# Paired one-hot compares, wider mask merges, reordered table loads, and new PSUM banks and finer handshakes for the top MLP

A Trainium2 kernel in raw Bass, reviewed for correctness before it was run.

## The reference

~~~python
import numpy as np
import jax
import jax.numpy as jnp
def _softmax(x, axis=-1):
    return jax.nn.softmax(x, axis=axis)
def _gelu(x):
    return jax.nn.gelu(x, approximate=True)
def _silu(x):
    return jax.nn.silu(x)
def _sigmoid(x):
    return jax.nn.sigmoid(x)
def _layernorm(x, axis=-1, eps=1e-05):
    m = jnp.mean(x, axis=axis, keepdims=True)
    v = jnp.var(x, axis=axis, keepdims=True)
    return (x - m) / jnp.sqrt(v + eps)
def _scatter_add(tgt, idx, src, axis=0):
    return tgt.at[idx].add(src)
def _segment_sum(src, seg, n):
    return jax.ops.segment_sum(src, seg, n)
kernel_name = 'mk_dlrm_tower_d1_rec_r8_eea472'
def setup_inputs(seed: int=0):
    np.random.seed(seed)
    _w = jnp.asarray
    def _rec_inputs():
        import jax
        import jax.numpy as jnp
        _tk = jax.random.key(seed)
        ids = jnp.stack([jax.random.randint(jax.random.fold_in(_tk, 200 + f), (512,), 0, v, jnp.int32) for f, v in enumerate([125000, 1000, 1000, 1000, 1250, 1000, 12500, 1000, 12500, 1250, 1250, 1250, 12500, 12500, 12500, 12500, 1000, 1250, 1000, 1000, 1000, 12500, 1000, 12500, 1250, 1250])], axis=1)
        tbl_0 = 0.05 * jax.random.normal(jax.random.fold_in(_tk, 500 + 0), (125000, 128), jnp.float32)
        tbl_1 = 0.05 * jax.random.normal(jax.random.fold_in(_tk, 500 + 1), (1000, 128), jnp.float32)
        tbl_2 = 0.05 * jax.random.normal(jax.random.fold_in(_tk, 500 + 2), (1000, 128), jnp.float32)
        tbl_3 = 0.05 * jax.random.normal(jax.random.fold_in(_tk, 500 + 3), (1000, 128), jnp.float32)
        tbl_4 = 0.05 * jax.random.normal(jax.random.fold_in(_tk, 500 + 4), (1250, 128), jnp.float32)
        tbl_5 = 0.05 * jax.random.normal(jax.random.fold_in(_tk, 500 + 5), (1000, 128), jnp.float32)
        tbl_6 = 0.05 * jax.random.normal(jax.random.fold_in(_tk, 500 + 6), (12500, 128), jnp.float32)
        tbl_7 = 0.05 * jax.random.normal(jax.random.fold_in(_tk, 500 + 7), (1000, 128), jnp.float32)
        tbl_8 = 0.05 * jax.random.normal(jax.random.fold_in(_tk, 500 + 8), (12500, 128), jnp.float32)
        tbl_9 = 0.05 * jax.random.normal(jax.random.fold_in(_tk, 500 + 9), (1250, 128), jnp.float32)
        tbl_10 = 0.05 * jax.random.normal(jax.random.fold_in(_tk, 500 + 10), (1250, 128), jnp.float32)
        tbl_11 = 0.05 * jax.random.normal(jax.random.fold_in(_tk, 500 + 11), (1250, 128), jnp.float32)
        tbl_12 = 0.05 * jax.random.normal(jax.random.fold_in(_tk, 500 + 12), (12500, 128), jnp.float32)
        tbl_13 = 0.05 * jax.random.normal(jax.random.fold_in(_tk, 500 + 13), (12500, 128), jnp.float32)
        tbl_14 = 0.05 * jax.random.normal(jax.random.fold_in(_tk, 500 + 14), (12500, 128), jnp.float32)
        tbl_15 = 0.05 * jax.random.normal(jax.random.fold_in(_tk, 500 + 15), (12500, 128), jnp.float32)
        tbl_16 = 0.05 * jax.random.normal(jax.random.fold_in(_tk, 500 + 16), (1000, 128), jnp.float32)
        tbl_17 = 0.05 * jax.random.normal(jax.random.fold_in(_tk, 500 + 17), (1250, 128), jnp.float32)
        tbl_18 = 0.05 * jax.random.normal(jax.random.fold_in(_tk, 500 + 18), (1000, 128), jnp.float32)
        tbl_19 = 0.05 * jax.random.normal(jax.random.fold_in(_tk, 500 + 19), (1000, 128), jnp.float32)
        tbl_20 = 0.05 * jax.random.normal(jax.random.fold_in(_tk, 500 + 20), (1000, 128), jnp.float32)
        tbl_21 = 0.05 * jax.random.normal(jax.random.fold_in(_tk, 500 + 21), (12500, 128), jnp.float32)
        tbl_22 = 0.05 * jax.random.normal(jax.random.fold_in(_tk, 500 + 22), (1000, 128), jnp.float32)
        tbl_23 = 0.05 * jax.random.normal(jax.random.fold_in(_tk, 500 + 23), (12500, 128), jnp.float32)
        tbl_24 = 0.05 * jax.random.normal(jax.random.fold_in(_tk, 500 + 24), (1250, 128), jnp.float32)
        tbl_25 = 0.05 * jax.random.normal(jax.random.fold_in(_tk, 500 + 25), (1250, 128), jnp.float32)
        _rk = jax.random.fold_in(_tk, 7)
        r_bottom_output = -0.000520686 + 1.00062 * jax.random.normal(jax.random.fold_in(_rk, 101), (512, 128), jnp.float32)
        W_top1 = 0.0456912 * jax.random.normal(jax.random.fold_in(_tk, 801), (479, 512), jnp.float32)
        W_top2 = 0.0441942 * jax.random.normal(jax.random.fold_in(_tk, 802), (512, 256), jnp.float32)
        W_top3 = 0.0625 * jax.random.normal(jax.random.fold_in(_tk, 803), (256, 1), jnp.float32)
        b_top1 = jnp.zeros((512,), jnp.float32)
        b_top2 = jnp.zeros((256,), jnp.float32)
        return (r_bottom_output, ids, tbl_0, tbl_1, tbl_2, tbl_3, tbl_4, tbl_5, tbl_6, tbl_7, tbl_8, tbl_9, tbl_10, tbl_11, tbl_12, tbl_13, tbl_14, tbl_15, tbl_16, tbl_17, tbl_18, tbl_19, tbl_20, tbl_21, tbl_22, tbl_23, tbl_24, tbl_25, W_top1, b_top1, W_top2, b_top2, W_top3)
    r_bottom_output, ids, tbl_0, tbl_1, tbl_2, tbl_3, tbl_4, tbl_5, tbl_6, tbl_7, tbl_8, tbl_9, tbl_10, tbl_11, tbl_12, tbl_13, tbl_14, tbl_15, tbl_16, tbl_17, tbl_18, tbl_19, tbl_20, tbl_21, tbl_22, tbl_23, tbl_24, tbl_25, W_top1, b_top1, W_top2, b_top2, W_top3 = _rec_inputs()
    def _L0_rec_setup():
        import jax, jax.numpy as jnp
        import numpy as np
        NUM_FEATURES = 27
        _TRIU_I, _TRIU_J = np.triu_indices(NUM_FEATURES, k=1)
        key = jax.random.key(seed)
        k1, k2 = jax.random.split(key)
        bottom_output = jax.random.normal(k1, (2048, 128), dtype=jnp.float32)
        embeddings = jax.random.normal(k2, (2048, 26, 128), dtype=jnp.float32)
        return {'bottom_output': bottom_output, 'embeddings': embeddings}
    _L0_rec_all = _L0_rec_setup()
    _L0_rec_in = {k: v for k, v in _L0_rec_all.items() if k in ()}
    del _L0_rec_all
    return {'r_bottom_output': r_bottom_output, 'ids': ids, 'tbl_0': tbl_0, 'tbl_1': tbl_1, 'tbl_2': tbl_2, 'tbl_3': tbl_3, 'tbl_4': tbl_4, 'tbl_5': tbl_5, 'tbl_6': tbl_6, 'tbl_7': tbl_7, 'tbl_8': tbl_8, 'tbl_9': tbl_9, 'tbl_10': tbl_10, 'tbl_11': tbl_11, 'tbl_12': tbl_12, 'tbl_13': tbl_13, 'tbl_14': tbl_14, 'tbl_15': tbl_15, 'tbl_16': tbl_16, 'tbl_17': tbl_17, 'tbl_18': tbl_18, 'tbl_19': tbl_19, 'tbl_20': tbl_20, 'tbl_21': tbl_21, 'tbl_22': tbl_22, 'tbl_23': tbl_23, 'tbl_24': tbl_24, 'tbl_25': tbl_25, 'W_top1': W_top1, 'b_top1': b_top1, 'W_top2': W_top2, 'b_top2': b_top2, 'W_top3': W_top3}
def reference(r_bottom_output, ids, tbl_0, tbl_1, tbl_2, tbl_3, tbl_4, tbl_5, tbl_6, tbl_7, tbl_8, tbl_9, tbl_10, tbl_11, tbl_12, tbl_13, tbl_14, tbl_15, tbl_16, tbl_17, tbl_18, tbl_19, tbl_20, tbl_21, tbl_22, tbl_23, tbl_24, tbl_25, W_top1, b_top1, W_top2, b_top2, W_top3):
    import jax
    import jax.numpy as jnp
    def _L0_rec_ref(bottom_output, embeddings):
        import jax, jax.numpy as jnp
        import numpy as np
        NUM_FEATURES = 27
        _TRIU_I, _TRIU_J = np.triu_indices(NUM_FEATURES, k=1)
        all_emb = jnp.concatenate([bottom_output[:, None, :], embeddings], axis=1)
        gram = jnp.einsum('bfd,bgd->bfg', all_emb, all_emb)
        return gram[:, _TRIU_I, _TRIU_J]
    e = jnp.stack([tbl_0[ids[:, 0]], tbl_1[ids[:, 1]], tbl_2[ids[:, 2]], tbl_3[ids[:, 3]], tbl_4[ids[:, 4]], tbl_5[ids[:, 5]], tbl_6[ids[:, 6]], tbl_7[ids[:, 7]], tbl_8[ids[:, 8]], tbl_9[ids[:, 9]], tbl_10[ids[:, 10]], tbl_11[ids[:, 11]], tbl_12[ids[:, 12]], tbl_13[ids[:, 13]], tbl_14[ids[:, 14]], tbl_15[ids[:, 15]], tbl_16[ids[:, 16]], tbl_17[ids[:, 17]], tbl_18[ids[:, 18]], tbl_19[ids[:, 19]], tbl_20[ids[:, 20]], tbl_21[ids[:, 21]], tbl_22[ids[:, 22]], tbl_23[ids[:, 23]], tbl_24[ids[:, 24]], tbl_25[ids[:, 25]]], axis=1)
    z = _L0_rec_ref(r_bottom_output, e)
    z = z.reshape(z.shape[0], -1)
    h = jnp.concatenate([z, r_bottom_output], axis=1)
    h = jnp.maximum(h @ W_top1 + b_top1, 0.0)
    h = jnp.maximum(h @ W_top2 + b_top2, 0.0)
    y = h @ W_top3
    return y
_drawn_inputs = setup_inputs
def setup_inputs(seed=0):
    import zlib
    import numpy as np
    out = dict(_drawn_inputs(seed))
    spreads = {'b_top1': (0.0, 0.1), 'b_top2': (0.0, 0.1)}
    factors = {}
    for name, (base, spread) in spreads.items():
        noise = np.random.default_rng([zlib.crc32(name.encode()), seed]).standard_normal(out[name].shape)
        drawn = base * np.exp(spread * noise) if base else spread * noise
        out[name] = jnp.asarray(drawn.astype(out[name].dtype))
    for name, factor in factors.items():
        out[name] = (out[name] * factor).astype(out[name].dtype)
    return out
~~~

## The kernel before

This version passed the check below.

~~~python
import concourse.bass as bass
from concourse import mybir
from contextlib import ExitStack
P = 128
B = 512
T = B // P
D = 128
NF = 27
FP = 32
NJ = 4
Q = P // NJ
HALF = NF // 2 + 1
NBLK = 3
H1, H2 = 512, 256
C1, C2 = H1 // P, H2 // P
ONEHOT = [1, 2, 3, 5, 7, 16, 18]
GATHER = [f for f in range(26) if f not in ONEHOT]
NO = len(ONEHOT)
NG = len(GATHER)
NT = NG + 1
CUT = NBLK * 4
TURN_SLOTS = [*range(CUT), *range(HALF, HALF + NT - CUT)]
HOT_SLOTS = [CUT, CUT + 1, NF - 1, *range(HALF + NT - CUT, NF - 1)]
SLOTS = [None] * NF
for _n, _s in enumerate(TURN_SLOTS):
    SLOTS[_s] = 0 if _n == 0 else GATHER[_n - 1] + 1
for _n, _s in enumerate(HOT_SLOTS):
    SLOTS[_s] = ONEHOT[_n] + 1
ROWS = [*range(NF), CUT, CUT + 1, NF - 1, CUT + 1, NF - 1]
OR = 8
OP = 125
TB = 4
_CUTS = [0, TB, 2 * TB, CUT, CUT + TB, *range(CUT + 2 * TB, NT - 1, TB), NT - 1, NT]
BATCHES = list(zip(_CUTS[:-1], _CUTS[1:]))
NBT = len(BATCHES)
NBANK = 2
NTBL = 3
FIRST = 4
WARM = 10
GH = 8
PARTS = [[*range(0, Q + 1, GH)] for _ in range(T)]
PARTS[-1].insert(-1, Q - GH // 2)
PARTS = [list(zip(p[:-1], p[1:])) for p in PARTS]
def parts_before(t):
    return sum(len(p) for p in PARTS[:t])
def steps():
    hot = [("hot", i) for i in range(NO)]
    turn = [[("turn", t, n) for n in range(NBT)] for t in range(T)]
    out = hot[:2]
    for n, x in enumerate(hot[2:]):
        out += turn[0][n:n + 1] + [x]
    out += turn[0][NO - 2:]
    for t in range(T - 1):
        gram = [("gram", t, h) for h in range(len(PARTS[t]))]
        l1, l2, l3 = ([(layer, t)] for layer in ("l1", "l2", "l3"))
        nxt = turn[t + 1]
        if t == 0:
            out += nxt[:1] + gram[:1] + nxt[1:2] + gram[1:] + nxt[2:4] + l1 + nxt[4:5] + l2 + nxt[5:] + l3
        else:
            out += gram[:2] + nxt[:1] + gram[2:] + nxt[1:3] + l1 + nxt[3:4] + l2 + nxt[4:] + l3
    t = T - 1
    return out + [("gram", t, h) for h in range(len(PARTS[t]))] + [("l1", t), ("l2", t), ("l3", t)]
STEPS = steps()
TURNS = [x for x in STEPS if x[0] == "turn"]
TAKERS = ["act" if x[1] == 0 or x[2] % 2 == 0 else "dve" for x in TURNS]
def column(s, row):
    if row < NF:
        c = s if s < row < s + HALF else s + HALF
        return c if c != row else None
    if row < NF + 3:
        return s if ROWS[row] == NF - 1 else s + HALF
    if s == 0:
        return CUT
    return CUT + 1 if s == 1 and ROWS[row] == NF - 1 else None
def pair_place():
    places = []
    for a in range(4):
        for b in range(NBLK):
            for row in range(FP):
                c = column(4 * b + a, row)
                if c is not None:
                    i, j = sorted((SLOTS[ROWS[row]], SLOTS[c]))
                    places.append((FP * a + row, b, i * NF - i * (i + 1) // 2 + j - i - 1))
    return places
def tower(nc, bottom, ids, ids_t, tbls, w1p, w1b, b1, w2, b2, w3, out):
    fp32, fp32r, bf16, i32 = (mybir.dt.float32, mybir.dt.float32r, mybir.dt.bfloat16, mybir.dt.int32)
    ALU = mybir.AluOpType
    ACT = mybir.ActivationFunctionType
    ctx = ExitStack()
    with ctx:
        def sb(name, shape, dt=fp32):
            return ctx.enter_context(nc.sbuf_tensor(name, shape, dt))
        def ps(name, shape):
            return ctx.enter_context(nc.psum_tensor(name, shape, fp32))
        def sem(name):
            return ctx.enter_context(nc.semaphore(name))
        ident = sb("ident", [P, P])
        ids_sb = sb("ids_sb", [P, T, 26], i32)
        emb = sb("emb", [P, T, NG + 1, D])
        embT = sb("embT", [P, T, Q, NJ, FP])
        z_sb = sb("z_sb", [P, 2, 2, NBLK + 1, NJ, Q])
        place_i = sb("place_i", [P, NBLK + 1, NJ, GH], i32)
        far = sb("far", [P, NBLK, NJ, GH])
        row_no = sb("row_no", [P, NJ, GH])
        main_row = sb("main_row", [P, 1])
        other = sb("other", [P, NBLK, NJ, GH], i32)
        corner = sb("corner", [P, NJ, GH], i32)
        w1p_sb = sb("w1p_sb", [P, NBLK, H1])
        w1b_sb = sb("w1b_sb", [P, H1])
        w2_sb = sb("w2_sb", [P, C1, H2])
        w3_sb = sb("w3_sb", [P, C2])
        b1_sb = sb("b1_sb", [P, C1])
        b2_sb = sb("b2_sb", [P, C2])
        h1_sb = sb("h1_sb", [P, C1, P])
        h2_sb = sb("h2_sb", [P, C2, P])
        y_sb = sb("y_sb", [1, B])
        warm_sb = sb("warm_sb", [P, B], bf16)
        row_i = sb("row_i", [P, OR], i32)
        row_f = sb("row_f", [P, OR])
        tbl_sb = sb("tbl_sb", [P, NTBL, OR, D])
        upper_sb = sb("upper_sb", [P, 2, OR, D], fp32r)
        lower_sb = sb("lower_sb", [P, 2, OR, D], fp32r)
        ids_bc = sb("ids_bc", [P, NTBL, B], i32)
        hot = sb("hot", [P, 2, OR, B], fp32r)
        turn_ps = [ps(f"turn_ps{i}", [P, TB * P]) for i in range(NBANK)]
        gram_ps = [ps(f"gram_ps{i}", [P, GH, P]) for i in range(2)]
        low_ps = ps("low_ps", [P, 4, P])
        high_ps = ps("high_ps", [P, 4, P])
        h1_ps = [low_ps[:, 0, :], low_ps[:, 1, :], high_ps[:, 0, :], high_ps[:, 1, :]]
        h2_ps = [low_ps[:, 2, :], high_ps[:, 2, :]]
        y_ps = high_ps[0:1, 3, :]
        ids_in = sem("ids_in")
        bottom_in = sem("bottom_in")
        w1_in, w2_in, w3_in, bias_in = sem("w1_in"), sem("w2_in"), sem("w3_in"), sem("bias_in")
        tbl_in = [sem(f"tbl_in{i}") for i in range(NTBL)]
        first_in = sem("first_in")
        idbc_in = [sem(f"idbc_in{i}") for i in range(NTBL)]
        gathered = [[sem(f"gathered{t}_{n}") for n in range(NBT)] for t in range(T)]
        const_set = sem("const_set")
        ident_zero = sem("ident_zero")
        place_set = sem("place_set")
        row_ready = sem("row_ready")
        upper_ready = sem("upper_ready")
        lower_ready = sem("lower_ready")
        hot_ready = sem("hot_ready")
        warm_ready = sem("warm_ready")
        place_ready = sem("place_ready")
        other_ready = sem("other_ready")
        merged = sem("merged")
        z_ready = sem("z_ready")
        turn_done = sem("turn_done")
        hot_done = sem("hot_done")
        hot_out = sem("hot_out")
        turn_out = {"act": sem("turn_out_act"), "dve": sem("turn_out_dve")}
        gram_done = sem("gram_done")
        gram_out = {"act": sem("gram_out_act"), "dve": sem("gram_out_dve")}
        l1_done, l2_done, l3_done = sem("l1_done"), sem("l2_done"), sem("l3_done")
        h1_act, h1_dve, h2_act, h2_dve = sem("h1_act"), sem("h1_dve"), sem("h2_act"), sem("h2_dve")
        y_out = sem("y_out")
        stored = sem("stored")
        block = ctx.enter_context(nc.Block())
        def wait_turned(eng, u):
            e = TAKERS[u]
            eng.wait_ge(turn_out[e], sum(TAKERS[v] == e for v in range(u + 1)))
        def wait_features(eng, t):
            last = TURNS.index(("turn", t, NBT - 1))
            for e in ("act", "dve"):
                n = sum(TAKERS[v] == e for v in range(last + 1))
                if n:
                    eng.wait_ge(turn_out[e], n)
            if t == 0:
                eng.wait_ge(hot_out, NO)
        def take_turn(eng, copy, x):
            u = TURNS.index(x)
            s0, s1 = BATCHES[x[2]]
            eng.wait_ge(turn_done, u + 1)
            src = turn_ps[u % NBANK][:, 0:(s1 - s0) * P].rearrange("p (s j q) -> p j q s", s=s1 - s0, j=NJ)
            first = TURN_SLOTS[s0]
            dst = embT[:, x[1], :, :, first:first + s1 - s0].rearrange("p q j s -> p j q s")
            copy(dst, src).then_inc(turn_out[TAKERS[u]], 1)
        def hot_bank(i):
            return gram_ps[i % 2][:, 0:TB, :].rearrange("p g c -> p (g c)")
        def take_gram(eng, copy, t, h, quadrants, who):
            n = parts_before(t) + h
            q0, q1 = PARTS[t][h]
            eng.wait_ge(gram_done, n + 1)
            if h == 0 and t >= 2:
                eng.wait_ge(l1_done, 2 * (t - 1))
            for j in quadrants:
                own = gram_ps[q0 // GH % 2][FP * j:FP * (j + 1), q0 % GH:q0 % GH + q1 - q0, FP * j:FP * (j + 1)]\
                    .rearrange("p q (w b a) -> p w b q a", w=2, a=4)
                for a in range(4):
                    nb = NBLK + (a < 2)
                    last = copy(z_sb[FP * a:FP * (a + 1), t % 2, :, 0:nb, j, q0:q1],
                                own[:, :, 0:nb, :, a])
            last.then_inc(gram_out[who], 1)
        def merge(dve, t, m):
            parts = parts_before(t) + sum(q1 <= (m + 1) * GH for _, q1 in PARTS[t])
            for e in ("act", "dve"):
                dve.wait_ge(gram_out[e], parts)
            if t == 0 and m == 0:
                dve.wait_ge(other_ready, 1)
            part = z_sb[:, t % 2, :, :, :, m * GH:(m + 1) * GH]
            nc.vector.copy_predicated(part[:, 0, 0], other[:, 0], part[:, 1, 0]).then_inc(merged, 1)
            nc.vector.copy_predicated(part[:, 0, 1:NBLK], other[:, 1:NBLK], part[:, 1, 1:NBLK])
            dve.wait_ge(merged, t * (Q // GH) + m + 1)
            nc.vector.copy_predicated(part[0:2 * FP, 0, 0], corner[0:2 * FP], part[0:2 * FP, 0, NBLK])\
                .then_inc(z_ready, 1)
        def place_masks(dve):
            dve.wait_ge(place_set, 1)
            for a in range(4):
                quad = slice(FP * a, FP * (a + 1))
                nc.vector.tensor_scalar(far[quad], place_i[quad, 0:NBLK], float(-FP * a - a - HALF // 2), None,
                                        ALU.add).then_inc(place_ready, 1)
                nc.vector.tensor_scalar(row_no[quad], place_i[quad, 0], float(-FP * a), None, ALU.add)\
                    .then_inc(place_ready, 1)
            dve.wait_ge(place_ready, 8)
            nc.vector.tensor_tensor(far[:], far[:], far[:], ALU.mult).then_inc(place_ready, 1)
            nc.vector.tensor_scalar(main_row[:], row_no[:, 0, 0:1], NF + 1.5, None, ALU.is_lt).then_inc(place_ready, 1)
            nc.vector.tensor_scalar(corner[:], row_no[:], NF + 2.5, None, ALU.is_gt)
            dve.wait_ge(place_ready, 10)
            nc.vector.tensor_scalar(other[:], far[:], float((HALF // 2 - 1) ** 2) + 0.5, main_row[:, 0:1],
                                    ALU.is_gt, ALU.mult).then_inc(other_ready, 1)
        def relu(eng, who, out, src, bias):
            if who == "act":
                return nc.scalar.activation(out, src, ACT.Relu, bias=bias)
            return nc.vector.tensor_scalar(out, src, bias, 0.0, ALU.add, ALU.max)
        def layer1_out(eng, who, t):
            first, done = (0, h1_act) if who == "act" else (2, h1_dve)
            if t == 0:
                eng.wait_ge(bias_in, 32)
            eng.wait_ge(l1_done, 2 * t + 1 + (who == "dve"))
            for c in (first, first + 1):
                last = relu(eng, who, h1_sb[:, c, :], h1_ps[c], b1_sb[:, c:c + 1])
            last.then_inc(done, 1)
        def layer2_out(eng, who, t):
            m, done = (0, h2_act) if who == "act" else (1, h2_dve)
            eng.wait_ge(l2_done, 2 * t + 1 + m)
            relu(eng, who, h2_sb[:, m, :], h2_ps[m], b2_sb[:, m:m + 1]).then_inc(done, 1)
        @block.sync
        def _(sp):
            def load_table(i):
                if i >= NTBL:
                    sp.wait_ge(hot_done, i - NTBL + 1)
                sp.dma_start(ids_bc[:, i % NTBL, :], ids_t[ONEHOT[i]:ONEHOT[i] + 1, :].to_broadcast([P, B]))\
                  .then_inc(idbc_in[i % NTBL], 16)
                table = tbls[ONEHOT[i]].rearrange("(p r) d -> p r d", r=OR)
                first = FIRST if i == 0 else 0
                if i == 0:
                    sp.dma_start(tbl_sb[0:OP, 0, 0:first, :], table[:, 0:first, :]).then_inc(first_in, 16)
                sp.dma_start(tbl_sb[0:OP, i % NTBL, first:, :], table[:, first:, :]).then_inc(tbl_in[i % NTBL], 16)
            sp.dma_start(ids_sb[:], ids.rearrange("(p t) f -> p t f", p=P)).then_inc(ids_in, 16)
            load_table(0)
            load_table(1)
            sp.dma_start(emb[:, :, 0, :], bottom.rearrange("(p t) d -> p t d", p=P)).then_inc(bottom_in, 16)
            load_table(2)
            load_table(3) if NTBL > 3 else None
            sp.dma_start(w1p_sb[:], w1p).then_inc(w1_in, 16)
            sp.dma_start(w1b_sb[:], w1b).then_inc(w1_in, 16)
            sp.dma_start(w2_sb[:], w2.rearrange("(k p) n -> p k n", p=P)).then_inc(w2_in, 16)
            with nc.allow_non_contiguous_dma(reason="a few hundred bias and W_top3 values"):
                sp.dma_start(b1_sb[:], b1.rearrange("(c p) -> p c", p=P)).then_inc(bias_in, 16)
                sp.dma_start(b2_sb[:], b2.rearrange("(c p) -> p c", p=P)).then_inc(bias_in, 16)
                sp.dma_start(w3_sb[:], w3.rearrange("(c p) o -> p (c o)", p=P)).then_inc(w3_in, 16)
            for i in range(NTBL, NO):
                load_table(i)
            sp.wait_ge(y_out, T)
            sp.dma_start(out.rearrange("b o -> o b"), y_sb[:]).then_inc(stored, 16)
            sp.wait_ge(stored, 16)
        @block.gpsimd
        def _(pool):
            pool.memset(ident[:], 0.0).then_inc(ident_zero, 1)
            pool.iota(row_i[:], pattern=[[1, OR]], base=0, channel_multiplier=OR).then_inc(const_set, 1)
            pool.iota(place_i[:], pattern=[[-4, NBLK + 1], [0, NJ], [0, GH]], base=0,
                      channel_multiplier=1).then_inc(place_set, 1)
            pool.wait_ge(ident_zero, 1)
            pool.affine_select(out=ident[:], in_=ident[:], compare_op=ALU.not_equal, fill=1.0, base=0,
                               pattern=[[-1, P]], channel_multiplier=1).then_inc(const_set, 1)
            pool.wait_ge(ids_in, 16)
            for t in range(T):
                for n, (s0, s1) in enumerate(BATCHES):
                    for s in range(max(s0, 1), s1):
                        f = GATHER[s - 1]
                        pool.indirect_dma_start(emb[:, t, s, :], None, tbls[f],
                                                bass.IndirectOffsetOnAxis(ids_sb[:, t, f:f + 1], 0))\
                            .then_inc(gathered[t][n], 16)
        @block.scalar
        def _(act):
            def ready_table(i):
                b, a = i % 2, i % NTBL
                if i >= 2:
                    act.wait_ge(hot_done, i - 1)
                    act.wait_ge(lower_ready, i - 1)
                for r in range(0, OR, FIRST):
                    if i == 0 and r == 0:
                        act.wait_ge(first_in, 16)
                    else:
                        act.wait_ge(tbl_in[a], 16 * (i // NTBL + 1))
                    nc.scalar.copy(upper_sb[0:OP, b, r:r + FIRST], tbl_sb[0:OP, a, r:r + FIRST])\
                        .then_inc(upper_ready, 1)
            ready_table(0)
            for x in STEPS:
                if x[0] == "hot" and x[1] + 1 < NO:
                    ready_table(x[1] + 1)
                if x[0] == "hot":
                    i = x[1]
                    act.wait_ge(hot_done, i + 1)
                    for row in [n for n in range(FP) if ROWS[n] == HOT_SLOTS[i]]:
                        last = nc.scalar.copy(embT[:, :, :, :, row].rearrange("p t q j -> p t j q"),
                                              hot_bank(i).rearrange("p (j q t) -> p t j q", t=T, j=NJ))
                    last.then_inc(hot_out, 1)
                elif x[0] == "turn" and TAKERS[TURNS.index(x)] == "act":
                    take_turn(act, nc.scalar.copy, x)
                elif x[0] == "gram":
                    take_gram(act, nc.scalar.copy, x[1], x[2], (2, 3), "act")
                elif x[0] == "l1":
                    layer1_out(act, "act", x[1])
                elif x[0] == "l2":
                    layer2_out(act, "act", x[1])
                elif x[0] == "l3":
                    t = x[1]
                    act.wait_ge(l3_done, t + 1)
                    nc.scalar.copy(y_sb[:].rearrange("o (p t) -> o p t", t=T)[:, :, t], y_ps).then_inc(y_out, 1)
        @block.vector
        def _(dve):
            nc.vector.memset(warm_sb[:], 0.0).then_inc(warm_ready, 1)
            dve.wait_ge(const_set, 2)
            nc.vector.tensor_copy(row_f[:], row_i[:]).then_inc(row_ready, 1)
            dve.wait_ge(row_ready, 1)
            for i in range(NO):
                b, a = i % 2, i % NTBL
                dve.wait_ge(idbc_in[a], 16 * (i // NTBL + 1))
                if i >= 2:
                    dve.wait_ge(hot_done, i - 1)
                for r in range(OR):
                    nc.vector.tensor_scalar(hot[0:OP, b, r, :], ids_bc[0:OP, a, :], row_f[0:OP, r:r + 1],
                                            None, ALU.is_equal).then_inc(hot_ready, 1)
                dve.wait_ge(upper_ready, OR // FIRST * (i + 1))
                nc.vector.tensor_tensor(lower_sb[0:OP, b], tbl_sb[0:OP, a], upper_sb[0:OP, b].bitcast(fp32),
                                        ALU.subtract).then_inc(lower_ready, 1)
            place_masks(dve)
            for x in STEPS:
                if x[0] == "turn" and TAKERS[TURNS.index(x)] == "dve":
                    take_turn(dve, nc.vector.tensor_copy, x)
                elif x[0] == "gram":
                    t = x[1]
                    take_gram(dve, nc.vector.tensor_copy, t, x[2], (0, 1), "dve")
                    if x[2] >= 1 and PARTS[t][x[2]][0] % GH == 0:
                        merge(dve, t, PARTS[t][x[2]][0] // GH - 1)
                    if x[2] == len(PARTS[t]) - 1:
                        merge(dve, t, Q // GH - 1)
                elif x[0] == "l1":
                    layer1_out(dve, "dve", x[1])
                elif x[0] == "l2":
                    layer2_out(dve, "dve", x[1])
        @block.tensor
        def _(pe):
            pe.wait_ge(warm_ready, 1)
            for _ in range(WARM):
                nc.tensor.matmul(turn_ps[0][:], warm_sb[:, 0:P], warm_sb[:], start=True, stop=True)
            def hot_table(i):
                b, bank = i % 2, hot_bank(i)
                if i >= 2:
                    pe.wait_ge(hot_out, i - 1)
                for r in range(OR):
                    if r % FIRST == 0:
                        pe.wait_ge(upper_ready, OR // FIRST * i + r // FIRST + 1)
                    pe.wait_ge(hot_ready, OR * i + r + 1)
                    nc.tensor.matmul(bank, upper_sb[0:OP, b, r, :], hot[0:OP, b, r, :],
                                     start=(r == 0), stop=False)
                pe.wait_ge(lower_ready, i + 1)
                for r in range(OR):
                    last = nc.tensor.matmul(bank, lower_sb[0:OP, b, r, :], hot[0:OP, b, r, :],
                                            start=False, stop=(r == OR - 1))
                last.then_inc(hot_done, 1)
            def transposes(t, n):
                s0, s1 = BATCHES[n]
                u = TURNS.index(("turn", t, n))
                if n == 0 and t == 0:
                    pe.wait_ge(bottom_in, 16)
                    pe.wait_ge(const_set, 2)
                pe.wait_ge(gathered[t][n], 16 * (s1 - max(s0, 1)))
                if u >= NBANK:
                    wait_turned(pe, u - NBANK)
                for s in range(s0, s1):
                    last = nc.tensor.transpose(turn_ps[u % NBANK][:, (s - s0) * P:(s - s0 + 1) * P],
                                               emb[:, t, s, :], ident[:])
                last.then_inc(turn_done, 1)
            def gram(t, h):
                if h == 0:
                    wait_features(pe, t)
                n = parts_before(t) + h
                slot_used = n - 1 if PARTS[t][h][0] % GH == 0 else n - 2
                if slot_used > 0:
                    for who in ("act", "dve"):
                        pe.wait_ge(gram_out[who], slot_used)
                q0, q1 = PARTS[t][h]
                for q in range(q0, q1):
                    own = embT[:, t, q, :, :]
                    moving = bass.AP(own.tensor, own.offset, [own.ap[0], [FP, NJ], [HALF, 2], [1, 16]])
                    last = nc.tensor.matmul(
                        gram_ps[q // GH % 2][:, q % GH, :].rearrange("p (j w s) -> p j w s", j=NJ, w=2),
                        own.rearrange("p j s -> p (j s)"), moving, start=True, stop=True)
                last.then_inc(gram_done, 1)
            def layer1(t):
                if t == 0:
                    pe.wait_ge(w1_in, 32)
                else:
                    pe.wait_ge(y_out, t)
                for c in range(C1):
                    nc.tensor.matmul(h1_ps[c].rearrange("p (j q) -> p j q", j=NJ),
                                     w1b_sb[:, c * P:(c + 1) * P],
                                     embT[:, t, :, :, 0].rearrange("p q j -> p j q"),
                                     start=(c % 2 == 0), stop=False, skip_group_check=True)
                pe.wait_ge(z_ready, Q // GH * (t + 1))
                for c in range(C1):
                    for b in range(NBLK):
                        last = nc.tensor.matmul(h1_ps[c], w1p_sb[:, b, c * P:(c + 1) * P],
                                                z_sb[:, t % 2, 0, b, :, :].rearrange("p j q -> p (j q)"),
                                                start=False, stop=(b == NBLK - 1), skip_group_check=True)
                    if c % 2:
                        last.then_inc(l1_done, 1)
            def layer2(t):
                if t == 0:
                    pe.wait_ge(w2_in, 16)
                pe.wait_ge(h1_act, t + 1)
                for m in range(C2):
                    for c in range(C1):
                        if m == 0 and c == 2:
                            pe.wait_ge(h1_dve, t + 1)
                        last = nc.tensor.matmul(h2_ps[m], w2_sb[:, c, m * P:(m + 1) * P], h1_sb[:, c, :],
                                                start=(c == 0), stop=(c == C1 - 1))
                    last.then_inc(l2_done, 1)
            def layer3(t):
                if t == 0:
                    pe.wait_ge(w3_in, 16)
                pe.wait_ge(h2_act, t + 1)
                pe.wait_ge(h2_dve, t + 1)
                for m in range(C2):
                    last = nc.tensor.matmul(y_ps, w3_sb[:, m:m + 1], h2_sb[:, m, :],
                                            start=(m == 0), stop=(m == C2 - 1))
                last.then_inc(l3_done, 1)
            for x in STEPS:
                if x[0] == "hot":
                    hot_table(x[1])
                elif x[0] == "turn":
                    transposes(x[1], x[2])
                elif x[0] == "gram":
                    gram(x[1], x[2])
                elif x[0] == "l1":
                    layer1(x[1])
                elif x[0] == "l2":
                    layer2(x[1])
                else:
                    layer3(x[1])
_TABLES = [f"tbl_{f}" for f in range(26)]
def kernel(**inputs):
    import numpy as _np
    import concourse.bacc as _bacc
    from concourse import mybir as _mybir
    from concourse.bass_utils import run_bass_kernel_spmd as _run
    nc = _bacc.Bacc("TRN2", target_bir_lowering=False, num_devices=1)
    pairs = NF * (NF - 1) // 2
    w1 = _np.asarray(inputs["W_top1"])
    ids = _np.asarray(inputs["ids"])
    w1_pairs = _np.zeros((P, NBLK, H1), w1.dtype)
    for part, block, row in pair_place():
        w1_pairs[part, block] = w1[row]
    laid = {
        "r_bottom_output": inputs["r_bottom_output"],
        "ids": ids,
        "ids_t": ids.T,
        **{name: inputs[name] for name in _TABLES},
        "w1_pairs": w1_pairs,
        "w1_bottom": w1[pairs:],
        "b_top1": inputs["b_top1"], "W_top2": inputs["W_top2"], "b_top2": inputs["b_top2"],
        "W_top3": inputs["W_top3"],
    }
    arrays, aps = {}, {}
    for name, a in laid.items():
        a = _np.ascontiguousarray(a)
        arrays[f"in_{name}_dram"] = a
        aps[name] = nc.dram_tensor(f"in_{name}_dram", a.shape, _mybir.dt.from_np(a.dtype),
                                   kind="ExternalInput").ap()
    out = nc.dram_tensor("out_0_dram", (B, 1), _mybir.dt.float32, kind="ExternalOutput").ap()
    tower(nc, aps["r_bottom_output"], aps["ids"], aps["ids_t"], [aps[n] for n in _TABLES],
          aps["w1_pairs"], aps["w1_bottom"], aps["b_top1"], aps["W_top2"], aps["b_top2"],
          aps["W_top3"], out)
    r = _run(nc, [arrays], core_ids=[0])
    return r.results[0]["out_0_dram"]
~~~

## The change

The change shortens the critical path of the tower. It builds two one-hot rows per vector instruction by keeping `ids` and `ids - 1` side by side, loads tables as soon as their slot has been consumed, and merges two gram parts at once on the last tile. It also lets layer 2 and layer 3 start on each hidden chunk as it becomes ready. On the last tile it spreads layer 1 over four PSUM banks so that ScalarE and VectorE can drain it chunk by chunk.

~~~diff
--- before.py
+++ after.py
@@ -40,8 +40,10 @@
 GH = 8
 PARTS = [[*range(0, Q + 1, GH)] for _ in range(T)]
 PARTS[-1].insert(-1, Q - GH // 2)
 PARTS = [list(zip(p[:-1], p[1:])) for p in PARTS]
+MERGES = [[[], [(0, 1)], [(1, 2)], [(2, 3), (3, 4)]] for _ in range(T - 1)] + [[[], [(0, 2)], [], [], [(2, 4)]]]
+MG = 2
 def parts_before(t):
     return sum(len(p) for p in PARTS[:t])
 def steps():
     hot = [("hot", i) for i in range(NO)]
@@ -98,14 +100,14 @@
         ids_sb = sb("ids_sb", [P, T, 26], i32)
         emb = sb("emb", [P, T, NG + 1, D])
         embT = sb("embT", [P, T, Q, NJ, FP])
         z_sb = sb("z_sb", [P, 2, 2, NBLK + 1, NJ, Q])
-        place_i = sb("place_i", [P, NBLK + 1, NJ, GH], i32)
-        far = sb("far", [P, NBLK, NJ, GH])
-        row_no = sb("row_no", [P, NJ, GH])
+        place_i = sb("place_i", [P, NBLK + 1, NJ, MG * GH], i32)
+        far = sb("far", [P, NBLK, NJ, MG * GH])
+        row_no = sb("row_no", [P, NJ, MG * GH])
         main_row = sb("main_row", [P, 1])
-        other = sb("other", [P, NBLK, NJ, GH], i32)
-        corner = sb("corner", [P, NJ, GH], i32)
+        other = sb("other", [P, NBLK, NJ, MG * GH], i32)
+        corner = sb("corner", [P, NJ, MG * GH], i32)
         w1p_sb = sb("w1p_sb", [P, NBLK, H1])
         w1b_sb = sb("w1b_sb", [P, H1])
         w2_sb = sb("w2_sb", [P, C1, H2])
         w3_sb = sb("w3_sb", [P, C2])
@@ -119,17 +121,22 @@
         row_f = sb("row_f", [P, OR])
         tbl_sb = sb("tbl_sb", [P, NTBL, OR, D])
         upper_sb = sb("upper_sb", [P, 2, OR, D], fp32r)
         lower_sb = sb("lower_sb", [P, 2, OR, D], fp32r)
-        ids_bc = sb("ids_bc", [P, NTBL, B], i32)
+        ids_bc = sb("ids_bc", [P, NTBL, 2, B], i32)
         hot = sb("hot", [P, 2, OR, B], fp32r)
         turn_ps = [ps(f"turn_ps{i}", [P, TB * P]) for i in range(NBANK)]
         gram_ps = [ps(f"gram_ps{i}", [P, GH, P]) for i in range(2)]
         low_ps = ps("low_ps", [P, 4, P])
         high_ps = ps("high_ps", [P, 4, P])
-        h1_ps = [low_ps[:, 0, :], low_ps[:, 1, :], high_ps[:, 0, :], high_ps[:, 1, :]]
         h2_ps = [low_ps[:, 2, :], high_ps[:, 2, :]]
-        y_ps = high_ps[0:1, 3, :]
+        y_ps = low_ps[0:1, 3, :]
+        h1_banks = [[low_ps, low_ps, high_ps, high_ps]] * (T - 1)
+        h1_banks.append([low_ps, high_ps, *(x[:].rearrange("p (c n) -> p c n", c=4) for x in turn_ps)])
+        def h1_ps(t, c):
+            return h1_banks[t][c][:, h1_banks[t][:c].count(h1_banks[t][c]) if t < T - 1 else 0, :]
+        def h1_taker(t, c):
+            return ("act" if c < C1 // 2 else "dve") if t < T - 1 else ("act", "dve")[c % 2]
         ids_in = sem("ids_in")
         bottom_in = sem("bottom_in")
         w1_in, w2_in, w3_in, bias_in = sem("w1_in"), sem("w2_in"), sem("w3_in"), sem("bias_in")
         tbl_in = [sem(f"tbl_in{i}") for i in range(NTBL)]
@@ -139,8 +146,9 @@
         const_set = sem("const_set")
         ident_zero = sem("ident_zero")
         place_set = sem("place_set")
         row_ready = sem("row_ready")
+        less_ready = sem("less_ready")
         upper_ready = sem("upper_ready")
         lower_ready = sem("lower_ready")
         hot_ready = sem("hot_ready")
         warm_ready = sem("warm_ready")
@@ -154,9 +162,10 @@
         turn_out = {"act": sem("turn_out_act"), "dve": sem("turn_out_dve")}
         gram_done = sem("gram_done")
         gram_out = {"act": sem("gram_out_act"), "dve": sem("gram_out_dve")}
         l1_done, l2_done, l3_done = sem("l1_done"), sem("l2_done"), sem("l3_done")
-        h1_act, h1_dve, h2_act, h2_dve = sem("h1_act"), sem("h1_dve"), sem("h2_act"), sem("h2_dve")
+        h1_ready = {"act": sem("h1_act"), "dve": sem("h1_dve")}
+        h2_act, h2_dve = sem("h2_act"), sem("h2_dve")
         y_out = sem("y_out")
         stored = sem("stored")
         block = ctx.enter_context(nc.Block())
         def wait_turned(eng, u):
@@ -178,35 +187,36 @@
             first = TURN_SLOTS[s0]
             dst = embT[:, x[1], :, :, first:first + s1 - s0].rearrange("p q j s -> p j q s")
             copy(dst, src).then_inc(turn_out[TAKERS[u]], 1)
         def hot_bank(i):
-            return gram_ps[i % 2][:, 0:TB, :].rearrange("p g c -> p (g c)")
+            return gram_ps[(NO - i) % 2][:, 0:TB, :].rearrange("p g c -> p (g c)")
         def take_gram(eng, copy, t, h, quadrants, who):
             n = parts_before(t) + h
             q0, q1 = PARTS[t][h]
             eng.wait_ge(gram_done, n + 1)
             if h == 0 and t >= 2:
-                eng.wait_ge(l1_done, 2 * (t - 1))
+                eng.wait_ge(l1_done, C1 * (t - 1))
             for j in quadrants:
                 own = gram_ps[q0 // GH % 2][FP * j:FP * (j + 1), q0 % GH:q0 % GH + q1 - q0, FP * j:FP * (j + 1)]\
                     .rearrange("p q (w b a) -> p w b q a", w=2, a=4)
                 for a in range(4):
                     nb = NBLK + (a < 2)
                     last = copy(z_sb[FP * a:FP * (a + 1), t % 2, :, 0:nb, j, q0:q1],
                                 own[:, :, 0:nb, :, a])
             last.then_inc(gram_out[who], 1)
-        def merge(dve, t, m):
-            parts = parts_before(t) + sum(q1 <= (m + 1) * GH for _, q1 in PARTS[t])
+        def merge(dve, t, m0, m1):
+            parts = parts_before(t) + sum(q1 <= m1 * GH for _, q1 in PARTS[t])
             for e in ("act", "dve"):
                 dve.wait_ge(gram_out[e], parts)
-            if t == 0 and m == 0:
+            if t == 0 and m0 == 0:
                 dve.wait_ge(other_ready, 1)
-            part = z_sb[:, t % 2, :, :, :, m * GH:(m + 1) * GH]
-            nc.vector.copy_predicated(part[:, 0, 0], other[:, 0], part[:, 1, 0]).then_inc(merged, 1)
-            nc.vector.copy_predicated(part[:, 0, 1:NBLK], other[:, 1:NBLK], part[:, 1, 1:NBLK])
-            dve.wait_ge(merged, t * (Q // GH) + m + 1)
-            nc.vector.copy_predicated(part[0:2 * FP, 0, 0], corner[0:2 * FP], part[0:2 * FP, 0, NBLK])\
-                .then_inc(z_ready, 1)
+            part = z_sb[:, t % 2, :, :, :, m0 * GH:m1 * GH]
+            n = (m1 - m0) * GH
+            nc.vector.copy_predicated(part[:, 0, 0], other[:, 0, :, 0:n], part[:, 1, 0]).then_inc(merged, m1 - m0)
+            nc.vector.copy_predicated(part[:, 0, 1:NBLK], other[:, 1:NBLK, :, 0:n], part[:, 1, 1:NBLK])
+            dve.wait_ge(merged, t * (Q // GH) + m1)
+            nc.vector.copy_predicated(part[0:2 * FP, 0, 0], corner[0:2 * FP, :, 0:n], part[0:2 * FP, 0, NBLK])\
+                .then_inc(z_ready, m1 - m0)
         def place_masks(dve):
             dve.wait_ge(place_set, 1)
             for a in range(4):
                 quad = slice(FP * a, FP * (a + 1))
@@ -225,25 +235,23 @@
             if who == "act":
                 return nc.scalar.activation(out, src, ACT.Relu, bias=bias)
             return nc.vector.tensor_scalar(out, src, bias, 0.0, ALU.add, ALU.max)
         def layer1_out(eng, who, t):
-            first, done = (0, h1_act) if who == "act" else (2, h1_dve)
             if t == 0:
                 eng.wait_ge(bias_in, 32)
-            eng.wait_ge(l1_done, 2 * t + 1 + (who == "dve"))
-            for c in (first, first + 1):
-                last = relu(eng, who, h1_sb[:, c, :], h1_ps[c], b1_sb[:, c:c + 1])
-            last.then_inc(done, 1)
+            for c in [c for c in range(C1) if h1_taker(t, c) == who]:
+                eng.wait_ge(l1_done, C1 * t + (c + 1 if t == T - 1 else c // 2 * 2 + 2))
+                relu(eng, who, h1_sb[:, c, :], h1_ps(t, c), b1_sb[:, c:c + 1]).then_inc(h1_ready[who], 1)
         def layer2_out(eng, who, t):
             m, done = (0, h2_act) if who == "act" else (1, h2_dve)
             eng.wait_ge(l2_done, 2 * t + 1 + m)
             relu(eng, who, h2_sb[:, m, :], h2_ps[m], b2_sb[:, m:m + 1]).then_inc(done, 1)
         @block.sync
         def _(sp):
             def load_table(i):
                 if i >= NTBL:
-                    sp.wait_ge(hot_done, i - NTBL + 1)
-                sp.dma_start(ids_bc[:, i % NTBL, :], ids_t[ONEHOT[i]:ONEHOT[i] + 1, :].to_broadcast([P, B]))\
+                    sp.wait_ge(lower_ready, i - NTBL + 1)
+                sp.dma_start(ids_bc[:, i % NTBL, 0, :], ids_t[ONEHOT[i]:ONEHOT[i] + 1, :].to_broadcast([P, B]))\
                   .then_inc(idbc_in[i % NTBL], 16)
                 table = tbls[ONEHOT[i]].rearrange("(p r) d -> p r d", r=OR)
                 first = FIRST if i == 0 else 0
                 if i == 0:
@@ -253,26 +261,27 @@
             load_table(0)
             load_table(1)
             sp.dma_start(emb[:, :, 0, :], bottom.rearrange("(p t) d -> p t d", p=P)).then_inc(bottom_in, 16)
             load_table(2)
-            load_table(3) if NTBL > 3 else None
+            for i in range(NTBL, NO - 2):
+                load_table(i)
             sp.dma_start(w1p_sb[:], w1p).then_inc(w1_in, 16)
             sp.dma_start(w1b_sb[:], w1b).then_inc(w1_in, 16)
             sp.dma_start(w2_sb[:], w2.rearrange("(k p) n -> p k n", p=P)).then_inc(w2_in, 16)
             with nc.allow_non_contiguous_dma(reason="a few hundred bias and W_top3 values"):
                 sp.dma_start(b1_sb[:], b1.rearrange("(c p) -> p c", p=P)).then_inc(bias_in, 16)
                 sp.dma_start(b2_sb[:], b2.rearrange("(c p) -> p c", p=P)).then_inc(bias_in, 16)
                 sp.dma_start(w3_sb[:], w3.rearrange("(c p) o -> p (c o)", p=P)).then_inc(w3_in, 16)
-            for i in range(NTBL, NO):
+            for i in range(NO - 2, NO):
                 load_table(i)
             sp.wait_ge(y_out, T)
             sp.dma_start(out.rearrange("b o -> o b"), y_sb[:]).then_inc(stored, 16)
             sp.wait_ge(stored, 16)
         @block.gpsimd
         def _(pool):
             pool.memset(ident[:], 0.0).then_inc(ident_zero, 1)
             pool.iota(row_i[:], pattern=[[1, OR]], base=0, channel_multiplier=OR).then_inc(const_set, 1)
-            pool.iota(place_i[:], pattern=[[-4, NBLK + 1], [0, NJ], [0, GH]], base=0,
+            pool.iota(place_i[:], pattern=[[-4, NBLK + 1], [0, NJ], [0, MG * GH]], base=0,
                       channel_multiplier=1).then_inc(place_set, 1)
             pool.wait_ge(ident_zero, 1)
             pool.affine_select(out=ident[:], in_=ident[:], compare_op=ALU.not_equal, fill=1.0, base=0,
                                pattern=[[-1, P]], channel_multiplier=1).then_inc(const_set, 1)
@@ -287,8 +296,13 @@
         @block.scalar
         def _(act):
             def ready_table(i):
                 b, a = i % 2, i % NTBL
+                act.wait_ge(idbc_in[a], 16 * (i // NTBL + 1))
+                if i >= NTBL:
+                    act.wait_ge(hot_ready, OR * (i - NTBL + 1))
+                nc.scalar.activation(ids_bc[0:OP, a, 1, :], ids_bc[0:OP, a, 0, :], ACT.Copy, bias=-1.0)\
+                    .then_inc(less_ready, 1)
                 if i >= 2:
                     act.wait_ge(hot_done, i - 1)
                     act.wait_ge(lower_ready, i - 1)
                 for r in range(0, OR, FIRST):
@@ -304,12 +318,14 @@
                     ready_table(x[1] + 1)
                 if x[0] == "hot":
                     i = x[1]
                     act.wait_ge(hot_done, i + 1)
-                    for row in [n for n in range(FP) if ROWS[n] == HOT_SLOTS[i]]:
-                        last = nc.scalar.copy(embT[:, :, :, :, row].rearrange("p t q j -> p t j q"),
-                                              hot_bank(i).rearrange("p (j q t) -> p t j q", t=T, j=NJ))
-                    last.then_inc(hot_out, 1)
+                    for tiles in ([slice(0, T)] if i < NO - 1 else [slice(0, 1), slice(1, T)]):
+                        for row in [n for n in range(FP) if ROWS[n] == HOT_SLOTS[i]]:
+                            last = nc.scalar.copy(
+                                embT[:, tiles, :, :, row].rearrange("p t q j -> p t j q"),
+                                hot_bank(i).rearrange("p (j q t) -> p t j q", t=T, j=NJ)[:, tiles])
+                        last.then_inc(hot_out, 1)
                 elif x[0] == "turn" and TAKERS[TURNS.index(x)] == "act":
                     take_turn(act, nc.scalar.copy, x)
                 elif x[0] == "gram":
                     take_gram(act, nc.scalar.copy, x[1], x[2], (2, 3), "act")
@@ -331,11 +347,16 @@
                 b, a = i % 2, i % NTBL
                 dve.wait_ge(idbc_in[a], 16 * (i // NTBL + 1))
                 if i >= 2:
                     dve.wait_ge(hot_done, i - 1)
-                for r in range(OR):
-                    nc.vector.tensor_scalar(hot[0:OP, b, r, :], ids_bc[0:OP, a, :], row_f[0:OP, r:r + 1],
+                single = FIRST if i == 0 else 0
+                for r in range(single):
+                    nc.vector.tensor_scalar(hot[0:OP, b, r, :], ids_bc[0:OP, a, 0, :], row_f[0:OP, r:r + 1],
                                             None, ALU.is_equal).then_inc(hot_ready, 1)
+                dve.wait_ge(less_ready, i + 1)
+                for r in range(single, OR, 2):
+                    nc.vector.tensor_scalar(hot[0:OP, b, r:r + 2, :], ids_bc[0:OP, a], row_f[0:OP, r:r + 1],
+                                            None, ALU.is_equal).then_inc(hot_ready, 2)
                 dve.wait_ge(upper_ready, OR // FIRST * (i + 1))
                 nc.vector.tensor_tensor(lower_sb[0:OP, b], tbl_sb[0:OP, a], upper_sb[0:OP, b].bitcast(fp32),
                                         ALU.subtract).then_inc(lower_ready, 1)
             place_masks(dve)
@@ -344,12 +365,10 @@
                     take_turn(dve, nc.vector.tensor_copy, x)
                 elif x[0] == "gram":
                     t = x[1]
                     take_gram(dve, nc.vector.tensor_copy, t, x[2], (0, 1), "dve")
-                    if x[2] >= 1 and PARTS[t][x[2]][0] % GH == 0:
-                        merge(dve, t, PARTS[t][x[2]][0] // GH - 1)
-                    if x[2] == len(PARTS[t]) - 1:
-                        merge(dve, t, Q // GH - 1)
+                    for m0, m1 in MERGES[t][x[2]]:
+                        merge(dve, t, m0, m1)
                 elif x[0] == "l1":
                     layer1_out(dve, "dve", x[1])
                 elif x[0] == "l2":
                     layer2_out(dve, "dve", x[1])
@@ -388,8 +407,10 @@
                 last.then_inc(turn_done, 1)
             def gram(t, h):
                 if h == 0:
                     wait_features(pe, t)
+                if t == 0 and h == 1:
+                    pe.wait_ge(hot_out, NO + 1)
                 n = parts_before(t) + h
                 slot_used = n - 1 if PARTS[t][h][0] % GH == 0 else n - 2
                 if slot_used > 0:
                     for who in ("act", "dve"):
@@ -407,37 +428,36 @@
                     pe.wait_ge(w1_in, 32)
                 else:
                     pe.wait_ge(y_out, t)
                 for c in range(C1):
-                    nc.tensor.matmul(h1_ps[c].rearrange("p (j q) -> p j q", j=NJ),
+                    nc.tensor.matmul(h1_ps(t, c).rearrange("p (j q) -> p j q", j=NJ),
                                      w1b_sb[:, c * P:(c + 1) * P],
                                      embT[:, t, :, :, 0].rearrange("p q j -> p j q"),
-                                     start=(c % 2 == 0), stop=False, skip_group_check=True)
+                                     start=(t == T - 1 or c % 2 == 0), stop=False, skip_group_check=True)
                 pe.wait_ge(z_ready, Q // GH * (t + 1))
                 for c in range(C1):
                     for b in range(NBLK):
-                        last = nc.tensor.matmul(h1_ps[c], w1p_sb[:, b, c * P:(c + 1) * P],
+                        last = nc.tensor.matmul(h1_ps(t, c), w1p_sb[:, b, c * P:(c + 1) * P],
                                                 z_sb[:, t % 2, 0, b, :, :].rearrange("p j q -> p (j q)"),
                                                 start=False, stop=(b == NBLK - 1), skip_group_check=True)
-                    if c % 2:
-                        last.then_inc(l1_done, 1)
+                    last.then_inc(l1_done, 1)
             def layer2(t):
                 if t == 0:
                     pe.wait_ge(w2_in, 16)
-                pe.wait_ge(h1_act, t + 1)
                 for m in range(C2):
                     for c in range(C1):
-                        if m == 0 and c == 2:
-                            pe.wait_ge(h1_dve, t + 1)
+                        if m == 0:
+                            who = h1_taker(t, c)
+                            pe.wait_ge(h1_ready[who],
+                                       C1 // 2 * t + [h1_taker(t, i) for i in range(c + 1)].count(who))
                         last = nc.tensor.matmul(h2_ps[m], w2_sb[:, c, m * P:(m + 1) * P], h1_sb[:, c, :],
                                                 start=(c == 0), stop=(c == C1 - 1))
                     last.then_inc(l2_done, 1)
             def layer3(t):
                 if t == 0:
                     pe.wait_ge(w3_in, 16)
-                pe.wait_ge(h2_act, t + 1)
-                pe.wait_ge(h2_dve, t + 1)
-                for m in range(C2):
+                for m, ready in enumerate((h2_act, h2_dve)):
+                    pe.wait_ge(ready, t + 1)
                     last = nc.tensor.matmul(y_ps, w3_sb[:, m:m + 1], h2_sb[:, m, :],
                                             start=(m == 0), stop=(m == C2 - 1))
                 last.then_inc(l3_done, 1)
             for x in STEPS:
~~~

## The check

The check is the build for the chip, then a run in the instruction-level simulator with its race detector on. The run must end, and the outputs must be finite and agree with the reference within bounds. The ways it can end:

A. it passes
B. a data race: two accesses to the same memory (SBUF, PSUM or DRAM) that nothing orders, a PSUM bank conflict among them
C. a semaphore race: a wait that different increments can meet, or an increment or clear that is not ordered with a wait and can change what the wait sees
D. deadlock or hang: instructions wait on each other for ever, whether the build finds the cycle, the simulator stops, or the run times out
E. NaN or inf turns up in an output or on the way
F. wrong values: finite, but they differ from the reference by more than the check allows
G. a read of memory that was never written or still holds another tile's data, or an access out of bounds
H. the build refuses the kernel: no space, an operand or instruction that the hardware rules do not allow, or a check of the builder such as low-precision accumulation
I. the chip stops the program with an error

## The review, before the run

**Layer 2 against layer 1's drain (least trusted).** For `t < T - 1`, `h1_banks` puts chunks 0 and 1 in `low_ps[:, 0]` and `low_ps[:, 1]`. `h2_ps[0]` is `low_ps[:, 2, :]`. `low_ps` is `[P, 4, P]` fp32, which is 2 KiB per partition, so all three share one bank on all four quadrants.

ScalarE drains both chunks and now increments `h1_ready["act"]` after each one. The old PE code waited `h1_act >= t + 1`, which came after both reads. The new wait for `m == 0, c == 0` is `C1 // 2 * t + 1`: 1, 3 and 5 for tiles 0, 1 and 2. That value is reached when only chunk 0 has been read.

PE may therefore write `low_ps[:, 2, :]` while ScalarE still reads `low_ps[:, 1, :]`. The wait for 2t+2 comes only before the `c == 1` matmul, after that first write has been issued.

Nothing in between supplies the missing order:
- On tile 0, PE runs `turn(1,4)` between l1 and l2. It is batch u = 10 and waits for batch 8, which ScalarE takes before l1.
- On tile 1, `turn(2,3)` waits for `turn(2,1)`, which VectorE takes before l1. Tile 2 has the same shape.

The remaining layer-1 matmuls and the transposes probably delay PE past the read, but that is timing, not an order. The Trainium skill's PSUM page says a TensorE write and a ScalarE read in one bank and quadrant collide even at disjoint columns.

The other places respect banks. `layer1_out` waits `c // 2 * 2 + 2`, so both low chunks are written before the drain. On the last tile each chunk has its own bank. `y_ps` moved to `low_ps`, so its first matmul does not meet VectorE reading `high_ps[:, 2, :]`.

**Last tile.** `turn_ps` is reused for chunks 2 and 3. `gram(3,0)` calls `wait_features`, which covers every earlier drain of those banks. Each chunk starts with `start=True` in its own bank. Safe.

**ids_bc and tbl_sb.** The load of table i waits `lower_ready >= i - 2`. VectorE's subtract for table i-3 follows its compares, its `less_ready` wait and its `upper_ready` wait. All readers of the slot on both engines have therefore finished. ScalarE rewrites plane 1 after `hot_ready >= 8 * (i - 2)`. Safe.

**hot_ready.** Table 0 gives 4 × 1 + 2 × 2 = 8, and the others give 4 × 2 = 8. PE waits `8i + r + 1`, which is met at or after the right pair. `ids - 1 == 8p + r` selects row r+1, and values below 1000 are exact in fp32.

**hot_out and gram banks.** The total is now 8. Table 6 uses `gram_ps[1]` and table 5 uses `gram_ps[0]`. `gram(0,0)` waits for 7 and `gram(0,1)` for 8. `turn(0,5)` is also drained after both table-6 copies. Safe.

**Merges.** `merged` and `z_ready` rise by 4 per tile. On the last tile (0,2) waits for 14 gram parts and (2,4) for 17. The masks are 16 wide and sliced to n, and their values are constant along that axis. Safe.

**Other counts.** `l1_done` is 4 per tile, and the z slot wait `C1 * (t - 1)` matches. `h1_ready` is 2 per engine per tile. `h1_sb` is rewritten only after the next `l1_done`, which follows layer 2 on PE.

**Deadlock.** SP now waits on `lower_ready` before the weights, but that depends only on tables already issued. No cycle was found.

**Space.** SBUF sums to about 210,950 bytes per partition, against about 208 KiB. It is tight but fits. PSUM uses 2 + 4 + 1 + 1 = 8 banks. Increments of 2 on compute instructions and `ACT.Copy` with an immediate bias carry a small build or value risk.

Chances: A 22%, B 64%, C 2%, D 2%, E 1%, F 3%, G 1%, H 4%, I 1%.

Forecast: B

## The result

The version failed with a data race.

~~~text
PsumBankConflict: PSUM bank conflict (core 0): PE WRITE(low_ps) and the earlier Activation READ(low_ps) both use PSUM bank 6, partitions 0-31, and nothing orders them: the earlier instruction is Activation instruction #76 and engine PE is only synchronized with Activation instructions through #75. Two engines may not access one 2048-byte PSUM bank within the same 32-partition quadrant at the same time, reads included and whether or not their bytes overlap (here partitions 0-127 on Activation and 0-127 on PE): the bank is one single-ported RAM per partition and the hardware does not arbitrate. On trn2 the NEFF runs to completion and NRT reports TRAINIUM_NC_ERROR_TYPE_PSUM_COLLISION (NRT_EXEC_COMPLETED_WITH_ERR, code 1004), a colliding read can return corrupted data and a colliding Activation or DVE write is mostly dropped; measured for every pairing of a PE write, an Activation read or write and a DVE read or write in one block, clean across quadrants and across banks. Order the two with a semaphore wait, or put them on different banks. (neuron-cc's scheduler fences such pairs, in a pass concourse does not run; Tile serializes the accesses to each PSUM bank.)
Prior Instruction I-454 : ACT Activation wait:S[l1_done]>=2 out=[dt.float32@h1_sb_set+128:[[512, 128], [1, 128]]] in=[dt.float32@low_ps_set+128:[[512, 128], [1, 128]], dt.float32@b1_sb_set+1:[[4, 128], [1, 1]], 1, 0] func=ActivationFunctionType.Relu  update:S[h1_act]++1
Current Instruction I-1310 :  PE Matmult wait:S[h1_act]>=1 out=[dt.float32@low_ps_set+256:[[512, 128], [1, 128]]] in=[dt.float32@h1_sb_set:[[512, 128], [1, 128]], dt.float32@w2_sb_set:[[1024, 128], [1, 128]]] start_tensor_calc=True stop_tensor_calc=False tile_size=(128, 128) tile_position=(0, 0) 
~~~

## The repair

A later version passed the same check. Against the failing version:

~~~diff
--- before.py
+++ after.py
@@ -447,8 +447,9 @@
                     for c in range(C1):
                         if m == 0:
                             who = h1_taker(t, c)
+                            upto = c + 1 if t == T - 1 else c // 2 * 2 + 2
                             pe.wait_ge(h1_ready[who],
-                                       C1 // 2 * t + [h1_taker(t, i) for i in range(c + 1)].count(who))
+                                       C1 // 2 * t + [h1_taker(t, i) for i in range(upto)].count(who))
                         last = nc.tensor.matmul(h2_ps[m], w2_sb[:, c, m * P:(m + 1) * P], h1_sb[:, c, :],
                                                 start=(c == 0), stop=(c == C1 - 1))
                     last.then_inc(l2_done, 1)
~~~

## Why

The fault is in `layer2`, in the wait ahead of its first matmul. For `t < T - 1`, `h1_banks` puts chunk 0 in `low_ps[:, 0, :]` and chunk 1 in `low_ps[:, 1, :]`. `h2_ps` puts layer 2's first output in `low_ps[:, 2, :]`. `low_ps` holds 4 × 128 fp32 values per partition, which is one 2 KiB bank.

Before the change, ScalarE ran both relus and then `last.then_inc(done, 1)`. PE's wait on `h1_act` for `t + 1` therefore meant that both reads of the low bank had ended. The change increments after each chunk:

`relu(eng, who, h1_sb[:, c, :], h1_ps(t, c), b1_sb[:, c:c + 1]).then_inc(h1_ready[who], 1)`

PE now waits for `C1 // 2 * t + [h1_taker(t, i) for i in range(c + 1)].count(who)`. For tile 0 with `m == 0` and `c == 0` this is 0 + 1 = 1. That count covers the data dependence, since the matmul reads only `h1_sb[:, 0, :]`. It does not cover the bank, because ScalarE may still be reading chunk 1. The wait for 2 comes before the `c == 1` matmul, after the first write has been issued.

The message fits this exactly:
- The prior instruction waits for `l1_done` of 2 (tile 0: `C1 * 0 + c // 2 * 2 + 2`). It reads `low_ps_set+128` and writes `h1_sb_set+128`, so it is chunk 1.
- The PE instruction waits for `h1_act` of 1, reads `h1_sb_set` at offset 0 and writes `low_ps_set+256`, so it is `m == 0`, `c == 0`.
- PE is synchronized through Activation instruction #75 and the read is #76, one instruction further. That is what a count of 1 leaves uncovered.

The step between `l1` and `l2` on tile 0 does not help. `turn(1,4)` is batch 10 and waits for batch 8, which ScalarE takes before `l1`.

The repair replaces `range(c + 1)` with `range(upto)`, where `upto` is `c // 2 * 2 + 2` on tiles before the last. For `c == 0` it becomes 2, so PE waits for `2t + 2`, which means both ScalarE reads have completed. This is a true order and cures the fault. On the last tile `upto` stays `c + 1`. There chunk 0 is alone in `low_ps` and chunk 1 alone in `high_ps`, so the finer wait is sound.

For `c == 2` the repair also raises the VectorE wait from `2t + 1` to `2t + 2`. The collision did not need that. During `m == 0` PE writes `low_ps` while VectorE reads `high_ps`, and the `c == 3` wait already covered both VectorE reads before `m == 1` writes `high_ps`. The waits for `c == 1` and `c == 3` keep their values.

The paired compares, table loads, merges and the move of `y_ps` are untouched by the repair, and the version with it passed. The run stopped at tile 0. The same arithmetic leaves tiles 1 and 2 open with waits of 3 and 5, but no message shows them.

## On a chip

Yes, if the two accesses overlap. The Trainium skill's PSUM page reports that a TensorE write against a ScalarE read in one bank and quadrant raises `PSUM_COLLISION` (status 1004) even at disjoint columns, and that colliding reads mostly return wrong data, which here would corrupt chunk 1 of `h1_sb`. Nothing shown tells whether this kernel's timing would make them overlap on a chip.

## The review in hindsight

The review was right about the letter and the lines, and tile 0, which the message shows, is one of the three tiles it named. The deciding step was to put the values of the new wait, "1, 3 and 5 for tiles 0, 1 and 2", beside the bank map: chunks 0 and 1 and `h2_ps[0]` share `low_ps`, so a count of 1 leaves the chunk 1 read uncovered.

It then looked for any other order, following the transposes between `l1` and `l2` to the batch each one waits for. It refused to count the expected delay of PE as an order: "but that is timing, not an order". The checker's message names the same pair of accesses.

The areas it closed as safe are unchanged in the repaired version, which passed. No real flaw shows.

## What to carry to other kernels

When one semaphore increment after a group of PSUM reads is split into an increment per read, recompute every wait for two needs: the data the waiter consumes, and the bank it is about to write. A count that is enough for the operand may leave another engine still reading a neighbouring column of the destination's bank. List which tiles share each 2 KiB bank and 32-partition quadrant, and require every earlier access to that bank and quadrant by another engine to be covered before the first write into it. Delay from other work in between is not an order.
